# MLP phase: second set of operand buffers for the final batch item's closing product

A Trainium2 kernel in raw Bass, reviewed for correctness before it was run.

## The reference

~~~python
import numpy as np
import jax
import jax.numpy as jnp
def _softmax(x, axis=-1):
    return jax.nn.softmax(x, axis=axis)
def _gelu(x):
    return jax.nn.gelu(x, approximate=True)
def _silu(x):
    return jax.nn.silu(x)
def _sigmoid(x):
    return jax.nn.sigmoid(x)
def _layernorm(x, axis=-1, eps=1e-05):
    m = jnp.mean(x, axis=axis, keepdims=True)
    v = jnp.var(x, axis=axis, keepdims=True)
    return (x - m) / jnp.sqrt(v + eps)
def _scatter_add(tgt, idx, src, axis=0):
    return tgt.at[idx].add(src)
def _segment_sum(src, seg, n):
    return jax.ops.segment_sum(src, seg, n)
kernel_name = 'mk_xattn_seq_d2_seqx_r4_6cfafa'
def setup_inputs(seed: int=0):
    np.random.seed(seed)
    _w = jnp.asarray
    def _rec_inputs():
        import jax
        import jax.numpy as jnp
        _rk = jax.random.key(seed)
        x = -0.0002928 + 1 * jax.random.normal(jax.random.fold_in(_rk, 1), (16, 256, 512), jnp.float32)
        _lenS = 256 - jax.random.randint(jax.random.fold_in(_rk, 7), (16,), 0, max(1, 256 // 4) + 1, jnp.int32)
        _lenS2 = 256 - jax.random.randint(jax.random.fold_in(_rk, 8), (16,), 0, max(1, 256 // 4) + 1, jnp.int32)
        _ctx_2048P = jax.random.normal(jax.random.fold_in(_rk, 11), (16, 16, 512), jnp.float32)
        _ctx_2048c = jax.random.dirichlet(jax.random.fold_in(_rk, 511), 0.3 * jnp.ones((16,), jnp.float32), (16, 256))
        _ctx_2048t = jnp.einsum('bsk,bkd->bsd', _ctx_2048c, _ctx_2048P)
        _ctx_2048t = _ctx_2048t * jax.lax.rsqrt(jnp.mean(jnp.square(_ctx_2048t)) + 1e-12) * 0.953939
        ctx_2048 = -1.39393e-06 + 0.999914 * (_ctx_2048t + 0.3 * jax.random.normal(jax.random.fold_in(_rk, 611), (16, 256, 512), jnp.float32))
        _validS = jnp.arange(256)[None, :] < _lenS[:, None]
        _validS2 = jnp.arange(256)[None, :] < _lenS2[:, None]
        _causal = jnp.tril(jnp.ones((256, 256), dtype=bool))
        mask_1x1xSxS2_fc1 = jnp.where(jnp.broadcast_to(_validS2[0:1, None, None, :], (1, 1, 256, 256)), 1.0, 0.0).astype(jnp.float32)
        mask_Bx1xSxS2_ff1 = jnp.where(jnp.ones((16, 1, 256, 256), dtype=bool), 1.0, 0.0).astype(jnp.float32)
        return (x, ctx_2048, mask_1x1xSxS2_fc1, mask_Bx1xSxS2_ff1)
    x, ctx_2048, mask_1x1xSxS2_fc1, mask_Bx1xSxS2_ff1 = _rec_inputs()
    def _L0_xattn_setup():
        import jax, jax.numpy as jnp
        import numpy as np
        H = 512
        NH = 16
        HD = H // NH
        EPS = 1e-05
        def gelu(x):
            return 0.5 * x * (1.0 + jnp.tanh(0.7978845608028654 * x * (1.0 + 0.044715 * x * x)))
        def layernorm(x, scale, bias):
            m = jnp.mean(x, axis=-1, keepdims=True)
            v = jnp.mean(jnp.square(x - m), axis=-1, keepdims=True)
            return (x - m) * jax.lax.rsqrt(v + EPS) * scale + bias
        def split_heads(x):
            b, s, _ = x.shape
            return x.reshape(b, s, NH, HD).transpose(0, 2, 1, 3)
        def merge_heads(x):
            b, nh, s, hd = x.shape
            return x.transpose(0, 2, 1, 3).reshape(b, s, nh * hd)
        def attention(q, k, v, mask):
            scores = jnp.einsum('bhqd,bhkd->bhqk', q, k) / jnp.sqrt(jnp.float32(HD))
            scores = scores * mask - 10000.0 * (1.0 - mask)
            probs = jax.nn.softmax(scores, axis=-1)
            return jnp.einsum('bhqk,bhkd->bhqd', probs, v)
        key = jax.random.key(seed)
        ks = jax.random.split(key, 16)
        b, s, t = (2, 256, 256)
        w = lambda k, i, o: jax.random.normal(k, (i, o), jnp.float32) * 0.02
        inp = {'hidden_states': jax.random.normal(ks[0], (b, s, H), jnp.float32), 'encoder_states': jax.random.normal(ks[1], (b, t, H), jnp.float32), 'ltor_mask': jnp.tril(jnp.ones((1, 1, s, s), jnp.float32)), 'cross_mask': jnp.ones((b, 1, s, t), jnp.float32), 'ln1_s': jnp.ones((H,), jnp.float32), 'ln1_b': jnp.zeros((H,), jnp.float32), 'w_qkv': w(ks[2], H, 3 * H), 'b_qkv': jnp.zeros((3 * H,), jnp.float32), 'w_ao': w(ks[3], H, H), 'b_ao': jnp.zeros((H,), jnp.float32), 'ln2_s': jnp.ones((H,), jnp.float32), 'ln2_b': jnp.zeros((H,), jnp.float32), 'w_q': w(ks[4], H, H), 'b_q': jnp.zeros((H,), jnp.float32), 'w_kv': w(ks[5], H, 2 * H), 'b_kv': jnp.zeros((2 * H,), jnp.float32), 'w_co': w(ks[6], H, H), 'b_co': jnp.zeros((H,), jnp.float32), 'ln3_s': jnp.ones((H,), jnp.float32), 'ln3_b': jnp.zeros((H,), jnp.float32), 'w1': w(ks[7], H, 4 * H), 'b1': jnp.zeros((4 * H,), jnp.float32), 'w2': w(ks[8], 4 * H, H), 'b2': jnp.zeros((H,), jnp.float32)}
        return inp
    _L0_xattn_all = _L0_xattn_setup()
    _L0_xattn_in = {k: v for k, v in _L0_xattn_all.items() if k in ('ln1_s', 'ln1_b', 'w_qkv', 'b_qkv', 'w_ao', 'b_ao', 'ln2_s', 'ln2_b', 'w_q', 'b_q', 'w_kv', 'b_kv', 'w_co', 'b_co', 'ln3_s', 'ln3_b', 'w1', 'b1', 'w2', 'b2')}
    del _L0_xattn_all
    def _L1_xattn_setup():
        import jax, jax.numpy as jnp
        import numpy as np
        B, C, CI, N = (16, 256, 128, 512)
        EPS = 1e-05
        def _conv1x1(w, b, x):
            return jnp.einsum('oc,bcn->bon', w, x) + b[None, :, None]
        key = jax.random.key(seed)
        ks = jax.random.split(key, 14)
        s = 0.02
        return {'x': jax.random.normal(ks[0], (B, C, N), jnp.float32), 'x_2': jax.random.normal(ks[1], (B, C, N), jnp.float32), 'theta_w': jax.random.normal(ks[2], (CI, C), jnp.float32) * s, 'theta_b': jax.random.normal(ks[3], (CI,), jnp.float32) * s, 'phi_w': jax.random.normal(ks[4], (CI, C), jnp.float32) * s, 'phi_b': jax.random.normal(ks[5], (CI,), jnp.float32) * s, 'g_w': jax.random.normal(ks[6], (CI, C), jnp.float32) * s, 'g_b': jax.random.normal(ks[7], (CI,), jnp.float32) * s, 'w_w': jax.random.normal(ks[8], (C, CI), jnp.float32) * s, 'w_b': jax.random.normal(ks[9], (C,), jnp.float32) * s, 'bn_gamma': jax.random.normal(ks[10], (C,), jnp.float32), 'bn_beta': jax.random.normal(ks[11], (C,), jnp.float32), 'bn_mean': jax.random.normal(ks[12], (C,), jnp.float32), 'bn_var': jax.random.uniform(ks[13], (C,), jnp.float32, 0.5, 1.5)}
    _L1_xattn_all = _L1_xattn_setup()
    _L1_xattn_in = {k: v for k, v in _L1_xattn_all.items() if k in ('theta_w', 'theta_b', 'phi_w', 'phi_b', 'g_w', 'g_b', 'w_w', 'w_b', 'bn_gamma', 'bn_beta', 'bn_mean', 'bn_var')}
    del _L1_xattn_all
    return {'x': x, 'ctx_2048': ctx_2048, 'mask_1x1xSxS2_fc1': mask_1x1xSxS2_fc1, 'mask_Bx1xSxS2_ff1': mask_Bx1xSxS2_ff1, 'L0_xattn_ln1_s': _L0_xattn_in['ln1_s'], 'L0_xattn_ln1_b': _L0_xattn_in['ln1_b'], 'L0_xattn_w_qkv': _L0_xattn_in['w_qkv'], 'L0_xattn_b_qkv': _L0_xattn_in['b_qkv'], 'L0_xattn_w_ao': _L0_xattn_in['w_ao'], 'L0_xattn_b_ao': _L0_xattn_in['b_ao'], 'L0_xattn_ln2_s': _L0_xattn_in['ln2_s'], 'L0_xattn_ln2_b': _L0_xattn_in['ln2_b'], 'L0_xattn_w_q': _L0_xattn_in['w_q'], 'L0_xattn_b_q': _L0_xattn_in['b_q'], 'L0_xattn_w_kv': _L0_xattn_in['w_kv'], 'L0_xattn_b_kv': _L0_xattn_in['b_kv'], 'L0_xattn_w_co': _L0_xattn_in['w_co'], 'L0_xattn_b_co': _L0_xattn_in['b_co'], 'L0_xattn_ln3_s': _L0_xattn_in['ln3_s'], 'L0_xattn_ln3_b': _L0_xattn_in['ln3_b'], 'L0_xattn_w1': _L0_xattn_in['w1'], 'L0_xattn_b1': _L0_xattn_in['b1'], 'L0_xattn_w2': _L0_xattn_in['w2'], 'L0_xattn_b2': _L0_xattn_in['b2'], 'L1_xattn_theta_w': _L1_xattn_in['theta_w'], 'L1_xattn_theta_b': _L1_xattn_in['theta_b'], 'L1_xattn_phi_w': _L1_xattn_in['phi_w'], 'L1_xattn_phi_b': _L1_xattn_in['phi_b'], 'L1_xattn_g_w': _L1_xattn_in['g_w'], 'L1_xattn_g_b': _L1_xattn_in['g_b'], 'L1_xattn_w_w': _L1_xattn_in['w_w'], 'L1_xattn_w_b': _L1_xattn_in['w_b'], 'L1_xattn_bn_gamma': _L1_xattn_in['bn_gamma'], 'L1_xattn_bn_beta': _L1_xattn_in['bn_beta'], 'L1_xattn_bn_mean': _L1_xattn_in['bn_mean'], 'L1_xattn_bn_var': _L1_xattn_in['bn_var']}
def reference(x, ctx_2048, mask_1x1xSxS2_fc1, mask_Bx1xSxS2_ff1, L0_xattn_ln1_s, L0_xattn_ln1_b, L0_xattn_w_qkv, L0_xattn_b_qkv, L0_xattn_w_ao, L0_xattn_b_ao, L0_xattn_ln2_s, L0_xattn_ln2_b, L0_xattn_w_q, L0_xattn_b_q, L0_xattn_w_kv, L0_xattn_b_kv, L0_xattn_w_co, L0_xattn_b_co, L0_xattn_ln3_s, L0_xattn_ln3_b, L0_xattn_w1, L0_xattn_b1, L0_xattn_w2, L0_xattn_b2, L1_xattn_theta_w, L1_xattn_theta_b, L1_xattn_phi_w, L1_xattn_phi_b, L1_xattn_g_w, L1_xattn_g_b, L1_xattn_w_w, L1_xattn_w_b, L1_xattn_bn_gamma, L1_xattn_bn_beta, L1_xattn_bn_mean, L1_xattn_bn_var):
    import jax
    import jax.numpy as jnp
    def _L0_xattn_ref(hidden_states, encoder_states, ltor_mask, cross_mask, ln1_s, ln1_b, w_qkv, b_qkv, w_ao, b_ao, ln2_s, ln2_b, w_q, b_q, w_kv, b_kv, w_co, b_co, ln3_s, ln3_b, w1, b1, w2, b2):
        import jax, jax.numpy as jnp
        import numpy as np
        H = 512
        NH = 16
        HD = H // NH
        EPS = 1e-05
        def gelu(x):
            return 0.5 * x * (1.0 + jnp.tanh(0.7978845608028654 * x * (1.0 + 0.044715 * x * x)))
        def layernorm(x, scale, bias):
            m = jnp.mean(x, axis=-1, keepdims=True)
            v = jnp.mean(jnp.square(x - m), axis=-1, keepdims=True)
            return (x - m) * jax.lax.rsqrt(v + EPS) * scale + bias
        def split_heads(x):
            b, s, _ = x.shape
            return x.reshape(b, s, NH, HD).transpose(0, 2, 1, 3)
        def merge_heads(x):
            b, nh, s, hd = x.shape
            return x.transpose(0, 2, 1, 3).reshape(b, s, nh * hd)
        def attention(q, k, v, mask):
            scores = jnp.einsum('bhqd,bhkd->bhqk', q, k) / jnp.sqrt(jnp.float32(HD))
            scores = scores * mask - 10000.0 * (1.0 - mask)
            probs = jax.nn.softmax(scores, axis=-1)
            return jnp.einsum('bhqk,bhkd->bhqd', probs, v)
        ln_out = layernorm(hidden_states, ln1_s, ln1_b)
        qkv = ln_out @ w_qkv + b_qkv
        q, k, v = jnp.split(qkv, 3, axis=-1)
        ctx = merge_heads(attention(split_heads(q), split_heads(k), split_heads(v), ltor_mask))
        attn_out = ctx @ w_ao + b_ao
        x = hidden_states + attn_out
        ln_out = layernorm(x, ln2_s, ln2_b)
        q = ln_out @ w_q + b_q
        kv = encoder_states @ w_kv + b_kv
        k, v = jnp.split(kv, 2, axis=-1)
        ctx = merge_heads(attention(split_heads(q), split_heads(k), split_heads(v), cross_mask))
        cross_out = ctx @ w_co + b_co
        x = x + cross_out
        ln_out = layernorm(x, ln3_s, ln3_b)
        mlp_out = gelu(ln_out @ w1 + b1) @ w2 + b2
        return x + mlp_out
    def _L1_xattn_ref(x, x_2, theta_w, theta_b, phi_w, phi_b, g_w, g_b, w_w, w_b, bn_gamma, bn_beta, bn_mean, bn_var):
        import jax, jax.numpy as jnp
        import numpy as np
        B, C, CI, N = (16, 256, 128, 512)
        EPS = 1e-05
        def _conv1x1(w, b, x):
            return jnp.einsum('oc,bcn->bon', w, x) + b[None, :, None]
        g_x = _conv1x1(g_w, g_b, x_2).transpose(0, 2, 1)
        theta_x = _conv1x1(theta_w, theta_b, x).transpose(0, 2, 1)
        phi_x = _conv1x1(phi_w, phi_b, x_2)
        W = jnp.einsum('bnc,bcm->bnm', theta_x, phi_x) / phi_x.shape[-1]
        y = jnp.einsum('bnm,bmc->bnc', W, g_x).transpose(0, 2, 1)
        wy = _conv1x1(w_w, w_b, y)
        inv_std = jax.lax.rsqrt(bn_var + EPS)
        wy = bn_gamma[None, :, None] * (wy - bn_mean[None, :, None]) * inv_std[None, :, None] + bn_beta[None, :, None]
        return wy + x
    x = _L0_xattn_ref(x, ctx_2048, mask_1x1xSxS2_fc1, mask_Bx1xSxS2_ff1, L0_xattn_ln1_s, L0_xattn_ln1_b, L0_xattn_w_qkv, L0_xattn_b_qkv, L0_xattn_w_ao, L0_xattn_b_ao, L0_xattn_ln2_s, L0_xattn_ln2_b, L0_xattn_w_q, L0_xattn_b_q, L0_xattn_w_kv, L0_xattn_b_kv, L0_xattn_w_co, L0_xattn_b_co, L0_xattn_ln3_s, L0_xattn_ln3_b, L0_xattn_w1, L0_xattn_b1, L0_xattn_w2, L0_xattn_b2)
    x = _L1_xattn_ref(x, ctx_2048, L1_xattn_theta_w, L1_xattn_theta_b, L1_xattn_phi_w, L1_xattn_phi_b, L1_xattn_g_w, L1_xattn_g_b, L1_xattn_w_w, L1_xattn_w_b, L1_xattn_bn_gamma, L1_xattn_bn_beta, L1_xattn_bn_mean, L1_xattn_bn_var)
    return x
_drawn_inputs = setup_inputs
def setup_inputs(seed=0):
    import zlib
    import numpy as np
    out = dict(_drawn_inputs(seed))
    spreads = {'L0_xattn_ln1_s': (1.0, 0.6),
     'L0_xattn_ln1_b': (0.0, 0.686),
     'L0_xattn_b_qkv': (0.0, 0.303),
     'L0_xattn_b_ao': (0.0, 0.1),
     'L0_xattn_ln2_s': (1.0, 0.6),
     'L0_xattn_ln2_b': (0.0, 0.8),
     'L0_xattn_b_q': (0.0, 2.0),
     'L0_xattn_b_kv': (0.0, 0.297),
     'L0_xattn_b_co': (0.0, 0.1),
     'L0_xattn_ln3_s': (1.0, 0.556),
     'L0_xattn_ln3_b': (0.0, 0.553),
     'L0_xattn_b1': (0.0, 0.277),
     'L0_xattn_b2': (0.0, 0.1)}
    factors = {'L0_xattn_w_qkv': 3.956,
     'L0_xattn_w_q': 8.0,
     'L1_xattn_theta_w': 3.431,
     'L1_xattn_theta_b': 8.0,
     'L1_xattn_phi_w': 3.284,
     'L1_xattn_phi_b': 8.0,
     'L1_xattn_g_w': 3.473,
     'L1_xattn_g_b': 8.0,
     'L1_xattn_w_w': 3.22,
     'L1_xattn_w_b': 15.015}
    for name, (base, spread) in spreads.items():
        noise = np.random.default_rng([zlib.crc32(name.encode()), seed]).standard_normal(out[name].shape)
        drawn = base * np.exp(spread * noise) if base else spread * noise
        out[name] = jnp.asarray(drawn.astype(out[name].dtype))
    for name, factor in factors.items():
        out[name] = (out[name] * factor).astype(out[name].dtype)
    return out
~~~

## The kernel before

This version passed the check below.

Parts that the change does not touch are left out, as marked.

~~~python
from contextlib import ExitStack
import numpy as np
import concourse.bass as bass
import concourse.mybir as mybir
F32 = mybir.dt.float32
F32R = mybir.dt.float32r
ALU = mybir.AluOpType
ACT = mybir.ActivationFunctionType
P = 128
B, S, H = 16, 256, 512
NH, HD = 16, 32
KT = H // P
TPB = S // P
BPB = 2
TOK = BPB * S
TT = TOK // P
NB = B // BPB
HPG = P // HD
NG = BPB * KT
FF = 4 * H
FT = FF // P
CI = 128
EPS = 1e-5
BIG = 3.0e38
DMA = 16
# ... lines 26 to 36 left out
def across(ap):
    n = ap.shape[0]
    return ap.rearrange("(a n) -> a n", a=1).broadcast_to([P, n])
def product(pe, out, stationary, moving, first, last):
    (sh, sl), (mh, ml) = stationary, moving
    pe.matmul(out, sh, mh, start=first, stop=False)
# ... lines 43 to 57 left out
class Room:
    def __init__(self, nc, stack, tag):
        self.nc, self.stack, self.tag, self.all_sems = nc, stack, tag, []
    def sb(self, name, shape, dtype=F32):
        return self.stack.enter_context(self.nc.sbuf_tensor(f"{self.tag}_{name}", shape, dtype))
    def ps(self, name, shape):
        return self.stack.enter_context(self.nc.psum_tensor(f"{self.tag}_{name}", shape, F32))
    def sem(self, name):
        self.all_sems.append(self.stack.enter_context(self.nc.semaphore(f"{self.tag}_{name}")))
# ... lines 67 to 83 left out
def nonlocal_phase(nc, a, m2t_dram, cb_dram):
    OC = S // P
    with ExitStack() as stack:
# ... lines 87 to 126 left out
        CONSTS = 12
# ... lines 128 to 135 left out
        def _(sp):
            def small_load(dst, src):
                sp.dma_start(dst, src, allow_slow_non_contiguous=True).then_inc(ld_c, DMA)
            small_load(raw_pg[:, 0, :], a["phi_w"])
            small_load(raw_pg[:, 1, :], a["g_w"])
# ... lines 141 to 147 left out
            small_load(pg_bias[:, CI:], across(a["g_b"]))
            sp.dma_start(theta_b[:, :], column(a["theta_b"]), allow_slow_non_contiguous=True).then_inc(ld_c, DMA)
            def load(b, par):
                wait(sp, split_l, b - 1)
                sp.dma_start(ctx[:, par, :, :], ctx_d[b]).then_inc(ld[par], DMA)
            def store(b, par):
                sp.wait_ge(ev_3, b + 1)
                sp.dma_start(m2t_dram[b], m2t[:, par, :]).then_inc(st[par], DMA)
                sp.wait_ge(ev_b, b + 1)
                sp.dma_start(cb_dram[b], cb[:, par, :]).then_inc(st[par], DMA)
# ... lines 158 to 178 left out
        def _(pe):
# ... lines 180 to 208 left out
            def chain_2(b, par):
                pe.wait_ge(ev_1, b + 1)
                pe.matmul(small[:, 1, 0:S], pgt[:, par, :], w_t[:, :], start=True, stop=True).then_inc(mm_2, 1)
            def chain_3(b, par):
                pe.wait_ge(ev_2, b + 1)
# ... lines 214 to 238 left out
        def _(act):
            act.wait_ge(pe_prep, 1)
            act.activation(pg_h[:, :, :], big[:, 0:OC, 0:2 * CI], ACT.Copy).then_inc(wh_done, 1)
            def hi(b, par):
                act.wait_ge(ld[par], (b - par) * (DMA // 2) + DMA)
                wait(act, mm_pg, 2 * b - 2)
                act.activation(ctx_h[:, par, :, :], ctx[:, par, :, :], ACT.Copy).then_inc(split_h, 1)
            def out(b, par):
                act.wait_ge(mm_1, b + 1)
                act.activation(pgt[:, par, :], small[:, 0, 0:CI], ACT.Copy).then_inc(ev_1, 1)
                act.wait_ge(mm_2, b + 1)
                act.activation(m1t[:, par, :], small[:, 1, 0:S], ACT.Copy).then_inc(ev_2, 1)
                act.wait_ge(mm_3, b + 1)
                wait(act, st[par], (b - par) * DMA)
                act.activation(m2t[:, par, :], small[:, 2, :], ACT.Copy).then_inc(ev_3, 1)
            def step(b, par):
                if not (isinstance(b, int) and b == B - 1):
# ... lines 256 to 262 left out
        def _(dve):
# ... lines 264 to 277 left out
            dve.wait_ge(wh_done, 1)
            dve.tensor_tensor(pg_l[:, :, :], big[:, 0:OC, 0:2 * CI], f32(pg_h[:, :, :]), ALU.subtract).then_inc(wl_done, 1)
            dve.wait_ge(pe_prep, 2)
            dve.tensor_copy(w_t[:, :], small[:, 0, 0:S]).then_inc(wt_done, 1)
            def lo(b, par):
                dve.wait_ge(split_h, b + 1)
                wait(dve, mm_pg, 2 * b - 2)
# ... lines 285 to 307 left out
def attention_phase(nc, tag, rows, context, mask, weights, biases, out_bias, ln_s, ln_b, out):
    cross = context is not None
    with ExitStack() as stack:
# ... lines 311 to 413 left out
        PER_BLOCK = NG + sum(len(a_) + len(b_) for a_, b_ in (in_slot(g, False, False) for g in range(NG)))
        X, E, Q, K_ = ([(c, n, 1) for n in range(4)] for c in "xeqk")
        if cross:
            BEFORE = [*E[:2], "split 1", "statistics", *E[2:], "normalise", "bias 1", *K_[:2], *X, "split 0", "fold 0",
                      "bias 0", "bias 2", Q[0], "scores", "split 2", Q[1], K_[2], "split 3", "maxima", K_[3]]
        else:
            BEFORE = ["statistics", "split 0", "normalise", *X, "fold 0", "bias 0", "split 1", Q[0], "fold 1", "bias 1",
                      "fold 2", "bias 2", K_[0], "scores", "split 2", K_[1], Q[1], "split 3", "maxima"]
        AFTER = [("o", 2, -1), ("o", 3, -1)]
# ... lines 423 to 452 left out
        def _(sp):
            def const(dst, src, sem=ld_c):
                sp.dma_start(dst, src, allow_slow_non_contiguous=True).then_inc(sem, DMA)
            def load_weights(c):
                raw, loaded, _ = raw_of(c)
                for t in range(KT):
                    if place[c] == 3:
                        sp.wait_ge(w_lo, t + 1)
                        if fold[order[0]]:
                            sp.wait_ge(folded, 1)
                    sp.dma_start(raw[:, t, :], weights[c][t * P:(t + 1) * P, :]).then_inc(loaded[t], DMA)
            def load_rows(blk, first):
                for t in range(TT):
                    if not first:
                        sp.wait_ge(x_lo, (blk - 1) * TT + (t + 1))
                    sp.dma_start(x[:, t, :], xd[blk * TT + t]).then_inc(ld_x[t], DMA)
            def load_context(blk, t):
                wait(sp, e_lo, blk * TT + (t - 1))
                sp.dma_start(e[:, t % 2, :], ed[blk * TT + t]).then_inc(ld_e[t % 2], DMA)
            def load_mask(blk, b):
                sp.wait_ge(biased, ((blk - 1) * NG + (b + 1) * KT) * HPG * TPB)
                sp.dma_start(mk[:, b, :, :], md[blk * BPB + b]).then_inc(ld_m[b], DMA)
            def load_res(blk, t):
                wait(sp, st_y[t % 2], (blk * 2 + t // 2) * DMA)
                sp.dma_start(res[:, t % 2, :], xd[blk * TT + t]).then_inc(ld_r[t % 2], DMA)
            def store(blk, t):
                sp.wait_ge(y_ok, blk * TT + (t + 1))
                sp.dma_start(yd[blk * TT + t], res[:, t % 2, :]).then_inc(st_y[t % 2], DMA)
            if cross:
# ... lines 482 to 497 left out
            for b in range(n_mask):
                sp.dma_start(mk[:, b, :, :], md[b]).then_inc(ld_m[b], DMA)
            load_weights(order[3])
            load_res(0, 0)
# ... lines 502 to 540 left out
        def _(pool):
# ... lines 542 to 549 left out
            def addend(blk, b):
                n = blk * n_mask + (b + 1)
                whole = lambda c: big_one[:, c:c + 1].unsqueeze(2).to_broadcast([P, TPB, S])
                pool.wait_ge(ld_m[b], (blk + 1) * DMA)
                pool.tensor_tensor(ma[:, b, :, :], mk[:, b, :, :], whole(0), ALU.subtract).then_inc(m1_ok, 1)
                pool.wait_ge(m1_ok, n)
                pool.tensor_tensor(ma[:, b, :, :], ma[:, b, :, :], whole(1), ALU.mult).then_inc(m_ok, 1)
            make_identity(pool, ident, made)
            for tile, value in ((half[:, :], -0.5), (eps[:, :], EPS), (big_one[:, 0:1], 1.0), (big_one[:, 1:2], 10000.0)):
# ... lines 559 to 585 left out
        def _(pe):
# ... lines 587 to 603 left out
            def steps_of(item, blk, first):
# ... lines 605 to 624 left out
                def step(t):
                    if t == 0:
# ... lines 627 to 629 left out
                        if kind == "q":
                            pe.wait_ge(x_lo, (tb + 1) * TT)
                        elif kind == "k":
                            pe.wait_ge(src_lo, (tb + 1) * TT)
# ... lines 634 to 644 left out
                return [lambda t=t: step(t) for t in range(KT)]
            def run(items, blk, first):
                for item in items:
                    for s in steps_of(item, blk, first):
# ... lines 649 to 696 left out
            def slot(blk, g, first, last, pre, pv, post):
# ... lines 698 to 712 left out
                run(post, blk, first)
            def after(pv, items):
                older()
                for j in range(HPG):
# ... lines 717 to 721 left out
        def _(act):
# ... lines 723 to 730 left out
            def read(item, blk, first):
# ... lines 732 to 747 left out
                else:
                    act.activation(v[:, n, :], o, ACT.Copy).then_inc(v_ok, 1)
            def exponentials(blk, g, j):
                grp = blk * NG + g
# ... lines 752 to 761 left out
            def weighed(blk, g, pv):
# ... lines 763 to 766 left out
                wait(act, cx_ok, grp)
                act.activation(rt[:, :], banks[:, bank, S:2 * S], ACT.Copy).then_inc(rt_ok, 1)
                act.wait_ge(cx_ok, grp + 1)
                act.activation(ct_h[:, f, b * S:(b + 1) * S], cx[:, :], ACT.Identity, bias=bias_sum[:, 2, f:f + 1])\
                   .then_inc(c_hi, 1)
            before = {"unit": lambda item: read(item, -1, True), "split": split_weights}
            def slot(blk, g, first, last, pre, pv, post):
# ... lines 774 to 785 left out
                for item in post:
                    read(item, blk, False)
            def after(pv, items):
                for j in range(HPG):
                    turned_out(NB - 1, NG - 1, j)
# ... lines 791 to 793 left out
        def _(dve):
            def split_weights(c):
# ... lines 796 to 800 left out
                for t in range(KT):
# ... lines 802 to 806 left out
                    else:
                        dve.tensor_tensor(lo, raw[:, t, :], hi, ALU.subtract).then_inc(w_lo, 1)
            def biases_of(c):
                dve.wait_ge(ld_c, n_consts * DMA)
# ... lines 811 to 833 left out
            def read(item, blk):
# ... lines 835 to 840 left out
                if kind in "xe":
# ... lines 842 to 844 left out
                    dve.tensor_tensor(lo[:, :, rows_], o.rearrange("p (f c) -> p f c", f=KT), f32(hi[:, :, rows_]),
                                      ALU.subtract).then_inc(lo_ok, 1)
                elif kind in "qk":
                    hi, lo, bias, hi_ok, lo_ok = (q_h, q_l, bias_q, q_hi, q_lo) if kind == "q" else \
                        (k_h, k_l, bias_sum[:, 1, :], k_hi, k_lo)
                    dve.wait_ge(hi_ok, tb * KT + (n + 1))
                    dve.scalar_tensor_tensor(lo[:, n, :], o, bias[:, n:n + 1], f32(hi[:, n, :]), ALU.add, ALU.subtract)\
                       .then_inc(lo_ok, 1)
                else:
                    dve.wait_ge(res_ok, tb * TT + (n + 1))
                    dve.tensor_tensor(res[:, n % 2, :], o, res[:, n % 2, :], ALU.add).then_inc(y_ok, 1)
            def mask_scores(blk, g, first):
                b = g // KT
                grp = blk * NG + g
                if cross:
                    dve.wait_ge(m_ok, blk * BPB + (b + 1))
                elif first:
                    dve.wait_ge(m_ok, 1)
# ... lines 863 to 883 left out
            def weighed(blk, g, pv):
# ... lines 885 to 888 left out
                wait(dve, c_hi, grp)
                dve.tensor_tensor(cx[:, :], banks[:, bank, 0:S], rt[:, :], ALU.mult).then_inc(cx_ok, 1)
                dve.wait_ge(c_hi, grp + 1)
                cols = slice(b * S, (b + 1) * S)
                dve.scalar_tensor_tensor(ct_l[:, f, cols], cx[:, :], bias_sum[:, 2, f:f + 1], f32(ct_h[:, f, cols]),
                                         ALU.add, ALU.subtract).then_inc(c_lo, 1)
            def normalise(blk, t):
                if t == 0:
                    dve.wait_ge(ln_rs, blk + 1)
                dve.tensor_scalar(x[:, t, :], x[:, t, :], mv[:, t, 0:1], rstd[:, t:t + 1],
                                  ALU.subtract, ALU.mult).then_inc(ln_x, 1)
            def normalise_all():
                for t in range(TT):
# ... lines 902 to 906 left out
            before = {"statistics": lambda: statistics(0), "normalise": normalise_all, "unit": lambda item: read(item, -1),
                      "split": split_weights, "bias": biases_of, "scores": lambda: mask_scores(0, 0, True),
                      "maxima": first_maxima}
            def slot(blk, g, first, last, pre, pv, post):
                pb, pg = (blk, g - 1) if g else (blk - 1, NG - 1)
                for item in pre:
                    read(item, blk)
                if g == 1 and not last:
                    normalise(blk + 1, 0)
                    normalise(blk + 1, 1)
                nb, ng = (blk, g + 1) if g + 1 < NG else (blk + 1, 0)
                more = g + 1 < NG or not last
                if more:
                    mask_scores(nb, ng, False)
                if pv is not None:
                    weighed(pb, pg, pv)
                inverses(blk, g)
                post = [item for item in post if item[0][0] != "v"]
                for j in range(HPG):
# ... lines 926 to 928 left out
                    if more:
                        maxima(nb, ng, j)
                    if g == 0 and not last:
                        row_statistics(blk + 1, j)
                    if g == 1 and not last and j < 2:
                        normalise(blk + 1, j + 2)
                if g == 0 and not last:
                    aggregate(blk + 1)
            def after(pv, items):
                weighed(NB - 1, NG - 1, pv)
                for item in items:
                    read(item, NB)
            phase(dve, before, slot, after)
def mlp_phase(nc, rows, w1, b1, w2, b2, ln_s, ln_b, m2t_dram, cb_dram, out):
    with ExitStack() as stack:
# ... lines 944 to 959 left out
        rstd = r.sb("rstd", [P, TT])
        xt_h = r.sb("xt_h", [P, KT, TOK], F32R)
        xt_l = r.sb("xt_l", [P, KT, TOK], F32R)
        hf = r.sb("hf", [P, 2, TOK])
        h_h = r.sb("h_h", [P, 2, TOK], F32R)
        h_l = r.sb("h_l", [P, 2, TOK], F32R)
        t_sb = r.sb("t_sb", [P, TT, H])
        t_h = r.sb("t_h", [P, TPB, H], F32R)
        t_l = r.sb("t_l", [P, TPB, H], F32R)
        m2 = r.sb("m2", [P, TPB * S])
        m2_h = r.sb("m2_h", [P, TPB * S], F32R)
        m2_l = r.sb("m2_l", [P, TPB * S], F32R)
        cb = r.sb("cb", [P, BPB, TPB])
        y = r.sb("y", [P, 2, H])
        acc = r.ps("acc", [P, TT, 512])
        hb = r.ps("hb", [P, 2, 512])
        banks = r.ps("banks", [P, 2, 512])
        made, half_ok = r.sem("made"), r.sem("half_ok")
        ld_c, ld_ln = r.sem("ld_c"), r.sem("ld_ln")
        ld_w, ld_x, ld_t, ld_m = r.sems("ld_w", 4), r.sems("ld_x", TT), r.sems("ld_t", TT), r.sem("ld_m")
        ld_b = r.sems("ld_b", BPB)
        st_y = r.sems("st_y", 2)
        w_hi, w_lo, w_lo0 = r.sem("w_hi"), r.sem("w_lo"), r.sem("w_lo0")
        ln_st, ln_mv, ln_ve, ln_rs = (r.sem(f"ln_{n}") for n in ("st", "mv", "ve", "rs"))
        ln_n, ln_g, ln_x = (r.sem(f"ln_{n}") for n in ("n", "g", "x"))
        x_g = r.sem("x_g")
        done, x_hi, x_lo = r.sem("done"), r.sem("x_hi"), r.sem("x_lo")
        h_done, h_act, h_hi, h_lo = (r.sem(n) for n in ("h_done", "h_act", "h_hi", "h_lo"))
        a_done, t_bias, t_ok = r.sem("a_done"), r.sem("t_bias"), r.sem("t_ok")
        t_hi, t_lo, m2_hi, m2_lo, y_ok = (r.sem(n) for n in ("t_hi", "t_lo", "m2_hi", "m2_lo", "y_ok"))
        block = r.block()
        xd = rows.rearrange("b (t p) n -> (b t) p n", p=P)
        yd = out.rearrange("b (t p) n -> (b t) p n", p=P)
        n_consts = 2
        first_chunks = [(1, t, 0) for t in range(KT)]
        slot_chunks = [[(2, f, 0)] + ([(1, f % KT, f // KT + 1)] if f // KT + 1 < KT else []) for f in range(FT)]
        chunks = first_chunks + [c for s in slot_chunks for c in s]
        number = {c: n for n, c in enumerate(chunks)}
        def split(n):
            return (w_lo0, n + 1) if n < len(first_chunks) else (w_lo, n + 1 - len(first_chunks))
        def parts_of(c):
            m, t, quarter = c
            cols = slice(quarter * 512, (quarter + 1) * 512)
            return (w1_h[:, t, cols], w1_l[:, t, cols]) if m == 1 else (w2_h[:, t, :], w2_l[:, t, :])
        AT = {3: (0, 0), 4: (0, 1), 9: (1, 0), 10: (1, 1)}
        TURNS = [("x", t, 1) for t in range(TT)]
        def read_out(unit, blk):
            kind, n, rel = unit
            if kind == "x":
                return x_lo, (blk + rel) * TT + (n + 1)
            return y_ok, (blk + rel + 1) * TT + (n[0] * TPB + n[1] + 1)
        def phase(eng, before, slot, after):
            units = Units()
            before([(u, units.take()) for u in TURNS])
            def body(blk, first, last):
                for f in range(FT):
                    unit = (("p", AT[f], -1), units.take()) if f in AT and not first else None
                    turns = [(u, units.take()) for u in TURNS] if f == FT - 1 and not last else []
                    slot(blk, f, first, last, unit, turns)
            body(0, True, False)
            with eng.Fori(1, NB - 1) as i:
                units.enter(i - 1, len(AT) + TT)
                body(i, False, False)
            units.leave(NB - 2)
            body(NB - 1, False, True)
            after([(("p", AT[f], -1), units.take()) for f in sorted(AT)])
        @block.sync
        def _(sp):
            def load_chunk(n):
                m, t, quarter = chunks[n]
                if n >= 4:
                    sp.wait_ge(*split(n - 4))
                src = w1[t * P:(t + 1) * P, quarter * 512:(quarter + 1) * 512] if m == 1 else w2[t * P:(t + 1) * P, :]
                sp.dma_start(t_sb[:, n % 4, :], src).then_inc(ld_w[n % 4], DMA)
            def load_rows(blk, first):
                for t in range(TT):
                    if not first:
                        sp.wait_ge(x_lo, (blk - 1) * TT + (t + 1))
                    sp.dma_start(x[:, t, :], xd[blk * TT + t]).then_inc(ld_x[t], DMA)
            def load_t(blk, t):
                sp.dma_start(t_sb[:, t, :], xd[blk * TT + t]).then_inc(ld_t[t], DMA)
            def load_m2(blk, b):
                sp.wait_ge(m2_lo, blk * BPB + (b + 1))
                sp.dma_start(m2[:, :], m2t_dram[blk * BPB + b]).then_inc(ld_m, DMA)
                sp.wait_ge(y_ok, blk * TT + (b + 1) * TPB)
                sp.dma_start(cb[:, b, :], cb_dram[blk * BPB + b]).then_inc(ld_b[b], DMA)
            def store(blk, b, t):
                sp.wait_ge(y_ok, (blk + 1) * TT + (b * TPB + t + 1))
                sp.dma_start(yd[blk * TT + (b * TPB + t)], y[:, t, :]).then_inc(st_y[t], DMA)
            for n in range(2):
                sp.sem_inc(st_y[n], DMA)
            load_rows(0, True)
            for dst, src in ((ln_scale, across(ln_s)), (ln_shift, across(ln_b))):
                sp.dma_start(dst[:, :], src).then_inc(ld_ln, DMA)
            for n in range(4):
                load_chunk(n)
            for dst, src in ((b1_col, column(b1)), (b2_row, across(b2))):
                sp.dma_start(dst[:, :], src, allow_slow_non_contiguous=True).then_inc(ld_c, DMA)
            load_rows(1, False)
            for n in range(4, len(chunks)):
                load_chunk(n)
            sp.wait_ge(*split(len(chunks) - 1))
            for t in range(TT):
                load_t(0, t)
            def body(blk, last):
                if not last:
                    load_rows(blk + 1, False)
                load_m2(blk - 1, 0)
                load_m2(blk - 1, 1)
                for b in range(BPB):
                    for t in range(TPB):
                        store(blk - 1, b, t)
                    for t in range(TPB):
                        load_t(blk, b * TPB + t)
            with sp.Fori(1, NB - 1) as i:
                body(i, False)
            body(NB - 1, True)
            load_m2(NB - 1, 0)
            load_m2(NB - 1, 1)
            for b in range(BPB):
                for t in range(TPB):
                    store(NB - 1, b, t)
# ... lines 1082 to 1084 left out
        def _(pool):
# ... lines 1086 to 1090 left out
            def normalise(blk):
                deviations(blk)
                wait_apart(pool, ln_rs, blk + 1)
                for t in range(TT):
                    pool.tensor_scalar(x[:, t, :], x[:, t, :], mv[:, t, 0:1], rstd[:, t:t + 1],
                                       ALU.subtract, ALU.mult).then_inc(ln_n, 1)
                    pool.wait_ge(ln_n, (blk - 1) * TT + (t + 1))
                    pool.tensor_tensor(x[:, t, :], x[:, t, :], ln_scale[:, :], ALU.mult).then_inc(ln_g, 1)
                    pool.wait_ge(ln_g, (blk - 1) * TT + (t + 1))
                    pool.tensor_tensor(x[:, t, :], x[:, t, :], ln_shift[:, :], ALU.add).then_inc(ln_x, 1)
            def add_bias(blk):
                for t in range(TT):
                    pool.wait_ge(ld_t[t], (blk + 1) * DMA)
                    pool.tensor_tensor(t_sb[:, t, :], t_sb[:, t, :], b2_row[:, :], ALU.add).then_inc(t_bias, 1)
            make_identity(pool, ident, made)
            pool.memset(half[:, :], -0.5).then_inc(half_ok, 1)
# ... lines 1107 to 1109 left out
            for n in range(len(first_chunks)):
                hi, lo = parts_of(chunks[n])
                pool.wait_ge(w_hi, n + 1)
                pool.tensor_tensor(lo, t_sb[:, n, :], f32(hi), ALU.subtract).then_inc(w_lo0, 1)
            pool.wait_ge(ld_ln, 2 * DMA)
            pool.wait_ge(ld_c, n_consts * DMA)
# ... lines 1116 to 1122 left out
        def _(pe):
# ... lines 1124 to 1133 left out
            def turn(item, blk):
# ... lines 1135 to 1138 left out
                for f in range(KT):
                    last = pe.transpose(banks[:, bank, f * P:(f + 1) * P], x[:, n, f * P:(f + 1) * P], ident[:, :])
                last.then_inc(done, 1)
            def hidden(blk, f, first):
                n = blk * FT + f
                if f == 0:
                    pe.wait_ge(x_lo, (blk + 1) * TT)
                if first and f % KT == 0:
                    pe.wait_ge(*split(number[(1, KT - 1, f // KT)]))
                wait(pe, h_act, n - 1)
                cols = slice(f * P, (f + 1) * P)
                for t in range(KT):
                    last = product(pe, hb[:, f % 2, :], (w1_h[:, t, cols], w1_l[:, t, cols]),
                                   (xt_h[:, t, :], xt_l[:, t, :]), t == 0, t == KT - 1)
                last.then_inc(h_done, 1)
            def second(blk, f, first):
                if first:
                    pe.wait_ge(*split(number[(2, f, 0)]))
                if f == 0:
                    wait(pe, t_ok, blk * TT)
                pe.wait_ge(h_lo, blk * FT + (f + 1))
                for t in range(TT):
                    rows_ = slice(t * P, (t + 1) * P)
                    last = product(pe, acc[:, t, :], (h_h[:, f % 2, rows_], h_l[:, f % 2, rows_]),
                                   (w2_h[:, f, :], w2_l[:, f, :]), f == 0, f == FT - 1)
                last.then_inc(a_done, 1)
            def last_product(item, blk):
                unit, (bank, _) = item
                b, o = unit[1]
                tb = blk + unit[2]
                occupy(unit, bank, blk)
                pe.wait_ge(t_lo, tb * BPB + (b + 1))
                pe.wait_ge(m2_lo, tb * BPB + (b + 2))
                for t in range(TPB):
                    cols = slice(t * S + o * P, t * S + (o + 1) * P)
                    last = product(pe, banks[:, bank, :], (m2_h[:, cols], m2_l[:, cols]), (t_h[:, t, :], t_l[:, t, :]),
                                   t == 0, t == TPB - 1)
                last.then_inc(done, 1)
            def before(items):
                pe.wait_ge(made, 2)
                for item in items:
                    turn(item, -1)
                older()
            def slot(blk, f, first, last, unit, turns):
                if f == 0 and not first:
                    older()
                hidden(blk, f, first)
                for item in turns[:2]:
                    turn(item, blk)
                if f:
                    second(blk, f - 1, first)
                if unit:
                    last_product(unit, blk)
                if f == FT - 1:
                    for item in turns[2:]:
                        turn(item, blk)
                    second(blk, f, first)
            def after(items):
                older()
                for item in items:
                    last_product(item, NB)
            phase(pe, before, slot, after)
        def split_of_t(blk, b):
            return t_sb[:, b * TPB:(b + 1) * TPB, :], t_h[:, :, :], t_l[:, :, :], blk * BPB + (b + 1)
        @block.scalar
        def _(act):
            def split_weights(c):
                n = number[c]
                act.wait_ge(ld_w[n % 4], (n // 4 + 1) * DMA)
                act.activation(parts_of(c)[0], t_sb[:, n % 4, :], ACT.Copy).then_inc(w_hi, 1)
            def turned(item, blk):
                (kind, n, rel), (bank, count) = item
                act.wait_ge(done, count)
                act.activation(xt_h[:, :, n * P:(n + 1) * P], banks[:, bank, :].rearrange("p (f c) -> p f c", f=KT),
                               ACT.Copy).then_inc(x_hi, 1)
            def split_t(blk, b):
                whole, hi, _, n = split_of_t(blk, b)
                act.wait_ge(t_ok, blk * TT + (b + 1) * TPB)
                act.wait_ge(y_ok, (blk + 1) * TT + b * TPB)
                act.activation(hi, whole, ACT.Copy).then_inc(t_hi, 1)
                act.wait_ge(ld_m, n * DMA)
                act.activation(m2_h[:, :], m2[:, :], ACT.Copy).then_inc(m2_hi, 1)
            def before(items):
                for c in first_chunks:
                    split_weights(c)
                for item in items:
                    turned(item, -1)
                act.wait_ge(ld_c, n_consts * DMA)
            def slot(blk, f, first, last, unit, turns):
                if first:
                    for c in slot_chunks[f]:
                        split_weights(c)
                n = blk * FT + f
                act.wait_ge(h_done, n + 1)
                wait(act, h_lo, n - 1)
                act.activation(hf[:, f % 2, :], hb[:, f % 2, :], ACT.Gelu_apprx_tanh, bias=b1_col[:, f:f + 1])\
                   .then_inc(h_act, 1)
                if not first and f in (0, 5):
                    split_t(blk - 1, f // 5)
                for item in turns:
                    turned(item, blk)
            def after(items):
                split_t(NB - 1, 0)
                split_t(NB - 1, 1)
            phase(act, before, slot, after)
        @block.vector
        def _(dve):
            def split_weights(c):
                n = number[c]
                hi, lo = parts_of(c)
                dve.wait_ge(w_hi, n + 1)
                dve.tensor_tensor(lo, t_sb[:, n % 4, :], f32(hi), ALU.subtract).then_inc(w_lo, 1)
            def statistics(blk):
                for t in range(TT):
                    dve.wait_ge(ld_x[t], (blk + 1) * DMA)
                    last = dve.bn_stats(stats[:, t, :], x[:, t, :])
                last.then_inc(ln_st, 1)
                wait_apart(dve, ln_st, blk + 1)
                for t in range(TT):
                    last = dve.bn_aggr(mv[:, t, :], stats[:, t, :])
                last.then_inc(ln_mv, 1)
            def turned(item, blk):
                (kind, n, rel), (bank, count) = item
                rows_ = slice(n * P, (n + 1) * P)
                dve.wait_ge(x_hi, (blk + rel) * TT + (n + 1))
                dve.tensor_tensor(xt_l[:, :, rows_], banks[:, bank, :].rearrange("p (f c) -> p f c", f=KT),
                                  f32(xt_h[:, :, rows_]), ALU.subtract).then_inc(x_lo, 1)
            def split_t(blk, b):
                whole, hi, lo, n = split_of_t(blk, b)
                dve.wait_ge(t_hi, n)
                dve.tensor_tensor(lo, whole, f32(hi), ALU.subtract).then_inc(t_lo, 1)
                dve.wait_ge(m2_hi, n)
                dve.tensor_tensor(m2_l[:, :], m2[:, :], f32(m2_h[:, :]), ALU.subtract).then_inc(m2_lo, 1)
            def last_out(item, blk):
                (kind, (b, o), rel), (bank, count) = item
                tb = blk + rel
                dve.wait_ge(done, count)
                dve.wait_ge(ld_b[b], (tb + 1) * DMA)
                dve.wait_ge(st_y[o], (tb * BPB + (b + 1)) * DMA)
                dve.scalar_tensor_tensor(y[:, o, :], banks[:, bank, :], cb[:, b, o:o + 1], t_sb[:, b * TPB + o, :],
                                         ALU.add, ALU.add).then_inc(y_ok, 1)
            def before(items):
                dve.sem_inc(y_ok, TT)
                dve.sem_inc(m2_lo, 1)
                statistics(0)
                dve.wait_ge(ld_ln, 2 * DMA)
                dve.wait_ge(ln_rs, 1)
                for t in range(TT):
                    dve.scalar_tensor_tensor(x[:, t, :], x[:, t, :], mv[:, t, 0:1], ln_scale[:, :],
                                             ALU.subtract, ALU.mult).then_inc(x_g, 1)
                for t in range(TT):
                    dve.wait_ge(x_g, t + 1)
                    dve.scalar_tensor_tensor(x[:, t, :], x[:, t, :], rstd[:, t:t + 1], ln_shift[:, :],
                                             ALU.mult, ALU.add).then_inc(ln_x, 1)
                for item in items:
                    turned(item, -1)
                statistics(1)
            def slot(blk, f, first, last, unit, turns):
# ... lines 1297 to 1300 left out
                dve.wait_ge(h_act, n + 1)
                if not (first and f < 2):
                    dve.wait_ge(a_done, n - 1)
                dve.tensor_copy(h_h[:, f % 2, :], hf[:, f % 2, :]).then_inc(h_hi, 1)
                dve.wait_ge(h_hi, n + 1)
                dve.tensor_tensor(h_l[:, f % 2, :], hf[:, f % 2, :], f32(h_h[:, f % 2, :]), ALU.subtract)\
                   .then_inc(h_lo, 1)
                if f == 1 and not first and not last:
                    statistics(blk + 1)
                if not first and f in (0, 5):
                    split_t(blk - 1, f // 5)
                if unit:
                    last_out(unit, blk)
                for item in turns:
                    turned(item, blk)
                if f == FT - 1:
                    dve.wait_ge(a_done, n + 1)
                    for t in range(TT):
                        dve.wait_ge(t_bias, blk * TT + (t + 1))
                        dve.tensor_tensor(t_sb[:, t, :], acc[:, t, :], t_sb[:, t, :], ALU.add).then_inc(t_ok, 1)
            def after(items):
                split_t(NB - 1, 0)
                for item in items[:2]:
                    last_out(item, NB)
                split_t(NB - 1, 1)
                for item in items[2:]:
                    last_out(item, NB)
            phase(dve, before, slot, after)
def decoder_layer_and_nonlocal(nc, a, out):
    m2t = nc.dram_tensor("m2t", [B, P, TPB * S], F32, kind="Internal").ap()
    cb = nc.dram_tensor("cb", [B, P, TPB], F32, kind="Internal").ap()
    x1 = nc.dram_tensor("x1", [B, S, H], F32, kind="Internal").ap()
    x2 = nc.dram_tensor("x2", [B, S, H], F32, kind="Internal").ap()
    nl = {k[len("L1_xattn_"):]: v for k, v in a.items() if k.startswith("L1_xattn_")}
    d = {k[len("L0_xattn_"):]: v for k, v in a.items() if k.startswith("L0_xattn_")}
    context = a["ctx_2048"]
    nonlocal_phase(nc, {**nl, "ctx": context}, m2t, cb)
    attention_phase(nc, "S", a["x"], None, a["mask_1x1xSxS2_fc1"],
                    [d["w_qkv"][:, c * H:(c + 1) * H] for c in range(3)] + [d["w_ao"]],
                    [d["b_qkv"][c * H:(c + 1) * H] for c in range(3)], d["b_ao"], d["ln1_s"], d["ln1_b"], x1)
    attention_phase(nc, "X", x1, context, a["mask_Bx1xSxS2_ff1"],
                    [d["w_q"], d["w_kv"][:, 0:H], d["w_kv"][:, H:2 * H], d["w_co"]],
                    [d["b_q"], d["b_kv"][0:H], d["b_kv"][H:2 * H]], d["b_co"], d["ln2_s"], d["ln2_b"], x2)
    mlp_phase(nc, x2, d["w1"], d["b1"], d["w2"], d["b2"], d["ln3_s"], d["ln3_b"], m2t, cb, out)
def kernel(**inputs):
    import concourse.bacc as bacc
    from concourse.bass_utils import run_bass_kernel_spmd
    nc = bacc.Bacc("TRN2", target_bir_lowering=False, num_devices=1)
    arrays, aps = {}, {}
    for name, value in inputs.items():
        arrays[name] = np.ascontiguousarray(value)
        aps[name] = nc.dram_tensor(name, arrays[name].shape, mybir.dt.from_np(arrays[name].dtype),
                                   kind="ExternalInput").ap()
    out = nc.dram_tensor("out", [B, S, H], F32, kind="ExternalOutput").ap()
    decoder_layer_and_nonlocal(nc, aps, out)
    return run_bass_kernel_spmd(nc, [arrays], core_ids=[0]).results[0]["out"]
~~~

## The change

At the tail of the MLP phase, the last two batch items shared `m2`, `t_h`/`t_l` and `m2_h`/`m2_l`, so the second item's load had to wait for the first item's split, and its high/low split had to wait until the first item's products were read out. By then the row buffer `x` and the transposed pair `xt_h`/`xt_l` have no further use, so the last item takes its raw matrix into `x[:, 0, :]` and its splits into slices of `xt_h` and `xt_l`. A helper `operands(b, end)` picks the buffers for every engine, and the extra load gets its own semaphore, `ld_m_end`. The vector engine can then do both splits before it reads out any of the four final products.

~~~diff
--- before.py
+++ after.py
@@ -977,8 +977,9 @@
         made, half_ok = r.sem("made"), r.sem("half_ok")
         ld_c, ld_ln = r.sem("ld_c"), r.sem("ld_ln")
         ld_w, ld_x, ld_t, ld_m = r.sems("ld_w", 4), r.sems("ld_x", TT), r.sems("ld_t", TT), r.sem("ld_m")
         ld_b = r.sems("ld_b", BPB)
+        ld_m_end = r.sem("ld_m_end")
         st_y = r.sems("st_y", 2)
         w_hi, w_lo, w_lo0 = r.sem("w_hi"), r.sem("w_lo"), r.sem("w_lo0")
         ln_st, ln_mv, ln_ve, ln_rs = (r.sem(f"ln_{n}") for n in ("st", "mv", "ve", "rs"))
         ln_n, ln_g, ln_x = (r.sem(f"ln_{n}") for n in ("n", "g", "x"))
@@ -996,8 +997,13 @@
         chunks = first_chunks + [c for s in slot_chunks for c in s]
         number = {c: n for n, c in enumerate(chunks)}
         def split(n):
             return (w_lo0, n + 1) if n < len(first_chunks) else (w_lo, n + 1 - len(first_chunks))
+        def operands(b, end=False):
+            whole = t_sb[:, b * TPB:(b + 1) * TPB, :]
+            if end and b == BPB - 1:
+                return whole, x[:, 0, :], xt_h[:, 0:TPB, :], xt_l[:, 0:TPB, :], xt_h[:, TPB, :], xt_l[:, TPB, :]
+            return whole, m2[:, :], t_h[:, :, :], t_l[:, :, :], m2_h[:, :], m2_l[:, :]
         def parts_of(c):
             m, t, quarter = c
             cols = slice(quarter * 512, (quarter + 1) * 512)
             return (w1_h[:, t, cols], w1_l[:, t, cols]) if m == 1 else (w2_h[:, t, :], w2_l[:, t, :])
@@ -1038,10 +1044,14 @@
                     sp.dma_start(x[:, t, :], xd[blk * TT + t]).then_inc(ld_x[t], DMA)
             def load_t(blk, t):
                 sp.dma_start(t_sb[:, t, :], xd[blk * TT + t]).then_inc(ld_t[t], DMA)
             def load_m2(blk, b):
-                sp.wait_ge(m2_lo, blk * BPB + (b + 1))
-                sp.dma_start(m2[:, :], m2t_dram[blk * BPB + b]).then_inc(ld_m, DMA)
+                if isinstance(blk, int) and blk * BPB + b == B - 1:
+                    sp.wait_ge(x_lo, NB * TT)
+                    sp.dma_start(operands(b, True)[1], m2t_dram[B - 1]).then_inc(ld_m_end, DMA)
+                else:
+                    sp.wait_ge(m2_lo, blk * BPB + (b + 1))
+                    sp.dma_start(m2[:, :], m2t_dram[blk * BPB + b]).then_inc(ld_m, DMA)
                 sp.wait_ge(y_ok, blk * TT + (b + 1) * TPB)
                 sp.dma_start(cb[:, b, :], cb_dram[blk * BPB + b]).then_inc(ld_b[b], DMA)
             def store(blk, b, t):
                 sp.wait_ge(y_ok, (blk + 1) * TT + (b * TPB + t + 1))
@@ -1161,18 +1171,19 @@
                     rows_ = slice(t * P, (t + 1) * P)
                     last = product(pe, acc[:, t, :], (h_h[:, f % 2, rows_], h_l[:, f % 2, rows_]),
                                    (w2_h[:, f, :], w2_l[:, f, :]), f == 0, f == FT - 1)
                 last.then_inc(a_done, 1)
-            def last_product(item, blk):
+            def last_product(item, blk, end=False):
                 unit, (bank, _) = item
                 b, o = unit[1]
                 tb = blk + unit[2]
                 occupy(unit, bank, blk)
                 pe.wait_ge(t_lo, tb * BPB + (b + 1))
                 pe.wait_ge(m2_lo, tb * BPB + (b + 2))
+                _, _, th, tl, mh, ml = operands(b, end)
                 for t in range(TPB):
                     cols = slice(t * S + o * P, t * S + (o + 1) * P)
-                    last = product(pe, banks[:, bank, :], (m2_h[:, cols], m2_l[:, cols]), (t_h[:, t, :], t_l[:, t, :]),
+                    last = product(pe, banks[:, bank, :], (mh[:, cols], ml[:, cols]), (th[:, t, :], tl[:, t, :]),
                                    t == 0, t == TPB - 1)
                 last.then_inc(done, 1)
             def before(items):
                 pe.wait_ge(made, 2)
@@ -1195,12 +1206,10 @@
                     second(blk, f, first)
             def after(items):
                 older()
                 for item in items:
-                    last_product(item, NB)
+                    last_product(item, NB, True)
             phase(pe, before, slot, after)
-        def split_of_t(blk, b):
-            return t_sb[:, b * TPB:(b + 1) * TPB, :], t_h[:, :, :], t_l[:, :, :], blk * BPB + (b + 1)
         @block.scalar
         def _(act):
             def split_weights(c):
                 n = number[c]
@@ -1210,15 +1219,17 @@
                 (kind, n, rel), (bank, count) = item
                 act.wait_ge(done, count)
                 act.activation(xt_h[:, :, n * P:(n + 1) * P], banks[:, bank, :].rearrange("p (f c) -> p f c", f=KT),
                                ACT.Copy).then_inc(x_hi, 1)
-            def split_t(blk, b):
-                whole, hi, _, n = split_of_t(blk, b)
+            def split_t(blk, b, end=False):
+                whole, raw, th, _, mh, _ = operands(b, end)
+                own = end and b == BPB - 1
                 act.wait_ge(t_ok, blk * TT + (b + 1) * TPB)
-                act.wait_ge(y_ok, (blk + 1) * TT + b * TPB)
-                act.activation(hi, whole, ACT.Copy).then_inc(t_hi, 1)
-                act.wait_ge(ld_m, n * DMA)
-                act.activation(m2_h[:, :], m2[:, :], ACT.Copy).then_inc(m2_hi, 1)
+                if not own:
+                    act.wait_ge(y_ok, (blk + 1) * TT + b * TPB)
+                act.activation(th, whole, ACT.Copy).then_inc(t_hi, 1)
+                act.wait_ge(*((ld_m_end, DMA) if own else (ld_m, (blk * BPB + (b + 1)) * DMA)))
+                act.activation(mh, raw, ACT.Copy).then_inc(m2_hi, 1)
             def before(items):
                 for c in first_chunks:
                     split_weights(c)
                 for item in items:
@@ -1237,10 +1248,10 @@
                     split_t(blk - 1, f // 5)
                 for item in turns:
                     turned(item, blk)
             def after(items):
-                split_t(NB - 1, 0)
-                split_t(NB - 1, 1)
+                split_t(NB - 1, 0, True)
+                split_t(NB - 1, 1, True)
             phase(act, before, slot, after)
         @block.vector
         def _(dve):
             def split_weights(c):
@@ -1262,14 +1273,15 @@
                 rows_ = slice(n * P, (n + 1) * P)
                 dve.wait_ge(x_hi, (blk + rel) * TT + (n + 1))
                 dve.tensor_tensor(xt_l[:, :, rows_], banks[:, bank, :].rearrange("p (f c) -> p f c", f=KT),
                                   f32(xt_h[:, :, rows_]), ALU.subtract).then_inc(x_lo, 1)
-            def split_t(blk, b):
-                whole, hi, lo, n = split_of_t(blk, b)
+            def split_t(blk, b, end=False):
+                whole, raw, th, tl, mh, ml = operands(b, end)
+                n = blk * BPB + (b + 1)
                 dve.wait_ge(t_hi, n)
-                dve.tensor_tensor(lo, whole, f32(hi), ALU.subtract).then_inc(t_lo, 1)
+                dve.tensor_tensor(tl, whole, f32(th), ALU.subtract).then_inc(t_lo, 1)
                 dve.wait_ge(m2_hi, n)
-                dve.tensor_tensor(m2_l[:, :], m2[:, :], f32(m2_h[:, :]), ALU.subtract).then_inc(m2_lo, 1)
+                dve.tensor_tensor(ml, raw, f32(mh), ALU.subtract).then_inc(m2_lo, 1)
             def last_out(item, blk):
                 (kind, (b, o), rel), (bank, count) = item
                 tb = blk + rel
                 dve.wait_ge(done, count)
@@ -1318,13 +1330,11 @@
                     for t in range(TT):
                         dve.wait_ge(t_bias, blk * TT + (t + 1))
                         dve.tensor_tensor(t_sb[:, t, :], acc[:, t, :], t_sb[:, t, :], ALU.add).then_inc(t_ok, 1)
             def after(items):
-                split_t(NB - 1, 0)
-                for item in items[:2]:
-                    last_out(item, NB)
-                split_t(NB - 1, 1)
-                for item in items[2:]:
+                split_t(NB - 1, 0, True)
+                split_t(NB - 1, 1, True)
+                for item in items:
                     last_out(item, NB)
             phase(dve, before, slot, after)
 def decoder_layer_and_nonlocal(nc, a, out):
     m2t = nc.dram_tensor("m2t", [B, P, TPB * S], F32, kind="Internal").ap()
~~~

## The check

The check is the build for the chip, then a run in the instruction-level simulator with its race detector on. The run must end, and the outputs must be finite and agree with the reference within bounds. The ways it can end:

A. it passes
B. a data race: two accesses to the same memory (SBUF, PSUM or DRAM) that nothing orders, a PSUM bank conflict among them
C. a semaphore race: a wait that different increments can meet, or an increment or clear that is not ordered with a wait and can change what the wait sees
D. deadlock or hang: instructions wait on each other for ever, whether the build finds the cycle, the simulator stops, or the run times out
E. NaN or inf turns up in an output or on the way
F. wrong values: finite, but they differ from the reference by more than the check allows
G. a read of memory that was never written or still holds another tile's data, or an access out of bounds
H. the build refuses the kernel: no space, an operand or instruction that the hardware rules do not allow, or a check of the builder such as low-precision accumulation
I. the chip stops the program with an error

## The review, before the run

The main risk is reuse of `x`, `xt_h` and `xt_l` while an earlier reader is still active. Counts use NB = 8, TT = 4, BPB = 2, FT = 16.

**`x[:, 0, :]` as DMA target.** Its last readers are the PE transposes for block 7. The new load follows `sp.wait_ge(x_lo, NB * TT)`, which is 32. `x_lo` rises by 4 in `before` and by 4 at `f == FT - 1` of blocks 0 to 6, so 32 in all. The 32nd increment follows `x_hi`, which follows `done` from the transposes. Earlier row reloads rely on the same chain. Vector statistics and Pool normalisation of `x` come before those transposes. No row load follows block 7, and the residual lives in `t_sb`. Safe.

**`xt_h` overwritten by the scalar engine.** The readers are `hidden(7, f)` on the PE and the vector subtraction in `turned`. The scalar engine has passed `act.wait_ge(h_done, n + 1)` with n = 127, so all 128 hidden products are complete. Those products themselves waited for `x_lo` at 32, so the vector reads are over too. `t_ok` at 32 adds a second chain through `a_done` 128.

**`xt_l` overwritten by the vector engine.** It follows `t_hi` 16 and the vector engine's own wait for `a_done` 128. Safe.

**Dropped `y_ok` wait.** `if not own` skips it only for the item that touches neither `t_h` nor `m2_h`. Item 14 keeps `y_ok >= 32`: 4 preset plus 28 outputs of blocks 0 to 6, so the old operands have been read.

**New operands to the PE.** Scalar writes `xt_h[:, 0:2, :]`, vector waits `t_hi` 16 and raises `t_lo` to 16; the matrix half goes through `m2_hi` 16 to `m2_lo` 17 (one preset). `last_product` waits for 15/16 for b = 0 and 16/17 for b = 1.

**Semaphores.** `ld_m` now ends at 240 and its last wait is 15 · 16 = 240. `ld_m_end` gets 16 once and is awaited at 16. The two matrix loads can be in flight together, but they have separate semaphores, so neither can fill the other's count. `ld_m_end` is created before `r.block()` like the rest. About 48 semaphores are named in this phase.

**Branch selection.** `isinstance(blk, int) and blk * BPB + b == B - 1` holds only for (7, 1). The peeled `body(NB - 1, True)` calls it with block 6, giving 12 and 13. Inside `Fori`, `blk` is not an int. All in-loop calls leave `end` false.

**Deadlock through the new vector order.** Both splits now precede all four `last_out` calls. The second split needs `m2_hi` 16, hence `ld_m_end`, hence the sync queue past `load_m2(7, 0)`. That needs `m2_lo` 15 and `y_ok` 30, both reached inside slot(7, ·). The following wait for `y_ok` 32 is reached at f = 10. Nothing there needs a block 7 output. The PE may fill both `banks` and stall in `occupy` for the third product; the vector engine does not wait for the PE in either split. The first `last_out` then frees a bank. `last_out` for b = 1 needs `st_y` at 256, which is the preset plus 15 stores; the 15th follows `y_ok` 33 or 34, from b = 0. No cycle.

**Shapes and dtypes.** `x[:, 0, :]` and `xt_h[:, TPB, :]` are 512 wide, as `m2` is; `xt_h[:, 0:TPB, :]` is [P, 2, 512], as `t_h` is. Slices 0, 1 and 2 are disjoint. The splits stay F32R, written by the same instruction kinds. No SBUF is added, all reads are of written data, and the arithmetic is unchanged.

**Removed helper.** The visible uses of `split_of_t` are all replaced; the omitted vector lines at the start of `slot` are unlikely to use it.

The place that deserves least trust is reuse of `xt_h`/`xt_l` without an explicit new wait; it rests on `h_done` 128 and `t_ok` 32, which suffice.

A 92%, B 3%, C 1%, D 1%, E 0.5%, F 1%, G 0.5%, H 1%, I 0%.

Forecast: A.

## The result

The version passed the check.

## Why

The change moves the last batch item onto other buffers, so it holds only if the old contents of `x`, `xt_h` and `xt_l` are dead by then. The visible code orders each of the three.

**`x[:, 0, :]`.** The new load follows `sp.wait_ge(x_lo, NB * TT)`, which is 32. `x_lo` rises by 4 in `before` and by 4 at the end of each of blocks 0 to 6, so 32 means that block 7's rows were transposed and split. Nothing loads rows into `x` after that, and the residual sits in `t_sb`. Written as `(NB - 1) * TT`, the wait would ask for 28 and by itself not cover block 7's rows, though `store(6, 1, 1)`, earlier in the same queue, waits for `y_ok` 32 in block 7 and would still hold the load back.

**`xt_h` and `xt_l`.** Their last PE readers are the hidden products of block 7. The scalar engine passed `act.wait_ge(h_done, n + 1)` with n = 127, so all 128 are complete before it reaches `split_t(NB - 1, 1, True)`. The vector engine writes item 15's parts into `xt_l` after `t_hi` 16 and its own `a_done` 128. No new wait was needed, because both engines already stand behind those products. The targets `xt_h[:, 0:TPB, :]` and `xt_h[:, TPB, :]` do not overlap. Slice `TPB - 1` for the second would have overwritten half of the first.

**Two loads in flight.** The load for item 15 no longer waits for item 14's split, so both can be outstanding. Item 14 takes `ld_m` to 15 · 16 = 240, where it is awaited, and item 15 has `ld_m_end` to itself. On `ld_m` alone, increments of both loads could have met the wait for 240 before item 14 had fully landed.

**The new vector order needs the dropped wait.** In code order, the scalar engine's second split comes before the end of its `after`. The vector engine's second split comes before its first `last_out`. With `b` = 1 the old `act.wait_ge(y_ok, (blk + 1) * TT + b * TPB)` asks for 34, which only `last_out` can raise from 32. Had it stayed, the scalar engine would have waited for `y_ok`, and the vector engine would have waited for `t_hi` 16 ahead of its readouts, for ever. `if not own` removes it, rightly, because item 15 touches neither `t_h` nor `m2_h`. Item 14 does touch them and keeps its wait, at 32.

**The readouts.** The PE waits for `t_lo` 15 and 16 and for `m2_lo` 16 and 17, and 17 is one preset plus 16 splits. `last_out` for `b` = 1 needs `st_y` at 256, one preset plus 15 stores. The 15th store follows `y_ok` 33 or 34, raised by the `b` = 0 readouts, so there is no cycle.

**Not settled.** The variants above are not run. The bodies of `occupy` and `older`, parts of the Pool engine and the start of the vector engine's `slot` are left out; the pass covers them, but the code shown does not explain them. No timing is shown, so whether the tail became shorter is open.

## On a chip

The pass does not show on silicon that the two overlapping matrix loads and the scalar engine's overwrite of `xt_h` behave as ordered here; no chip run is shown. The overwrite relies on one `h_done` increment standing for every earlier product of its chain, which the Trainium skill's page "TensorE: Matmul & The Clock Gate" supports, since it says matmuls start and complete in program order. The separate load semaphores follow the rule in "DMA: Bandwidth & Descriptors" that each slot in flight has its own.

## The review in hindsight

The forecast was right. Two steps decided it. The first was closing the reuse of `xt_h` and `xt_l` with waits that already existed, `h_done` 128 and `a_done` 128, instead of asking for a new one. The second was tracing the reversed order in the vector engine's `after` down to `st_y` 256 and finding no cycle. It also saw that two matrix loads can be outstanding and that their separate semaphores keep the counts apart.

There is one small gap in the deadlock step. It lists `m2_lo` 15 and `y_ok` 30 as what the sync queue must pass to reach the new load. It leaves out that `store(6, 1, 1)`, earlier in the same queue, already waits for `y_ok` 32. That stronger condition implies the others and is met at f = 10 of block 7, so the conclusion stands.

The review explained why the `y_ok` wait may be dropped, but not that it had to be. Kept at 34 beside the new vector order, it would have closed a cycle. The remark on `split_of_t` rested on lines left out and was rightly given as likely only.

## What to carry to other kernels

When a tail borrows buffers that look dead, find each buffer's last reader and last writer and check that every new writer already stands behind their completion; an existing wait may serve, but check that its count covers the final trip. When such a change lets two loads be in flight together and a wait is for one of them alone, give each its own semaphore, as the Trainium skill's "DMA: Bandwidth & Descriptors" asks. When one engine's order is reversed, recheck every wait on the others that the moved work used to satisfy: moving the work may deadlock unless a wait is dropped with it, and the buffers which that wait guarded must then be checked anew.
